# A change to a kernel

A Trainium2 kernel in raw Bass. Each change is traced through the code before it is run; then its result is given, and at the end why.

## The inputs

From the reference program:

~~~python
kernel_name = 'mk_flamingo_gated_d4_seqx_r8_97fbf6'
~~~

The reference program's inputs, by name, type and shape:

~~~text
x: float32 [2, 512, 128]
ctx_1024: float32 [2, 77, 128]
mask_1x1xSxS2_bk1: bool [1, 1, 512, 77]
mask_BxSx1_ik1: int32 [2, 512, 1]
g_xattn: float32 [4]
g_ffn: float32 [4]
L0_xattn_Wq: float32 [128, 128]
L0_xattn_Wk: float32 [128, 128]
L0_xattn_Wv: float32 [128, 128]
L0_xattn_Wp: float32 [128, 128]
L0_xattn_bp: float32 [128]
L0_xattn_lq1: float32 [4]
L0_xattn_lk1: float32 [4]
L0_xattn_lq2: float32 [4]
L0_xattn_lk2: float32 [4]
L0_xattn_subln_w: float32 [8]
L0_ffn_router_w: float32 [128, 8]
L0_ffn_w1: float32 [8, 128, 512]
L0_ffn_w2: float32 [8, 512, 128]
L1_xattn_Wq: float32 [128, 128]
L1_xattn_bq: float32 [128]
L1_xattn_Wk: float32 [128, 128]
L1_xattn_bk: float32 [128]
L1_xattn_Wv: float32 [128, 128]
L1_xattn_bv: float32 [128]
L1_xattn_Wo: float32 [128, 128]
L1_xattn_bo: float32 [128]
L1_ffn_W_r: float32 [128, 128]
L1_ffn_W_k: float32 [128, 128]
L1_ffn_W_v: float32 [128, 128]
L1_ffn_mu_r: float32 [128]
L1_ffn_mu_k: float32 [128]
L2_xattn_Wq: float32 [128, 128]
L2_xattn_bq: float32 [128]
L2_xattn_Wk: float32 [128, 128]
L2_xattn_bk: float32 [128]
L2_xattn_Wv: float32 [128, 128]
L2_xattn_bv: float32 [128]
L2_xattn_Wo: float32 [128, 128]
L2_xattn_bo: float32 [128]
L2_ffn_router_w: float32 [8, 128]
L2_ffn_router_bias: float32 [8]
L2_ffn_sw1: float32 [128, 256]
L2_ffn_sw3: float32 [128, 256]
L2_ffn_sw2: float32 [256, 128]
L2_ffn_ew1: float32 [8, 128, 128]
L2_ffn_ew2: float32 [8, 128, 128]
L3_xattn_Wq: float32 [128, 128]
L3_xattn_bq: float32 [128]
L3_xattn_Wk: float32 [128, 128]
L3_xattn_bk: float32 [128]
L3_xattn_Wv: float32 [128, 128]
L3_xattn_bv: float32 [128]
L3_xattn_Wo: float32 [128, 128]
L3_xattn_bo: float32 [128]
L3_ffn_mosa_router_w: float32 [128, 8]
L3_ffn_mosa_wqkv: float32 [128, 8, 192]
L3_ffn_mosa_wo: float32 [512, 128]
L3_ffn_dense_wqkv: float32 [128, 8, 192]
L3_ffn_dense_wo: float32 [512, 128]
~~~

## The kernel

This version passes the check below. Parts that the changes do not touch are left out, as marked.

~~~python
from contextlib import ExitStack
import numpy as np
import concourse.bass as bass
from concourse import mybir
F32 = mybir.dt.float32
I32 = mybir.dt.int32
U8 = mybir.dt.uint8
ALU = mybir.AluOpType
ACT = mybir.ActivationFunctionType
AX = mybir.AxisListType
D = 128
B = 2
T = 512
N = B * T
NT = N // 128
TB = T // 128
SK = 77
E = 8
CAP = N // E
F = 512
EPS = 1e-5
BIG = 3.0e38
NEG = -1.0e30
LAMBDA_INIT = 0.8 - 0.6 * float(np.exp(-0.3 * 4))
ATTN = [dict(layer=0, nsub=4, nh=8, qd=32, scale=0.5),
# ... lines 26 to 30 left out
KBANK = [4, 7, 6]
VBANK = [(6, 6), (2, 4), (2, 3)]
PREFETCHED = (1, 5, 7)
def centre_bank(i, b):
    return 5 if b and i in PREFETCHED else 2 * b
NHD = 8
HP = 64
ROT = 32
SEL = T // 8
FIRST_SPARSE = 4
SPARSE = [(0, "columns"), (0, "ranks")]
# ... lines 42 to 44 left out
SLOTS = SPARSE[:2] + [(0, None)] * 2 + SPARSE[2:16] + [(0, "y")] + SPARSE[16:]
def made(b, s):
    return SPARSE.index((b, s)) + 1
def pair_bank(r, j):
    return j if r < 2 else (4, 5, 4)[j]
ORDER = (3, 2, 0, 1)
GROUPS = [(4, [(3, 0), (3, 1), (3, 2), (3, 3)]), (5, [(2, 0), (2, 1), (2, 2), (0, 0)]), (1, [(1, 0), (1, 1)])]
def slot(u, j):
    n = 3 * (u - FIRST_SPARSE) + j
    return SLOTS[n] if 0 <= n < len(SLOTS) else (0, None)
def pool_tiles(c):
    return [0, 1, 2, 3] if c["layer"] == 2 else [0, 2]
TURNED_BANK = [0, 1, 4, 5, 2]
def signals(c):
    units = B * c["nsub"]
    parts = units * len(c["chunks"])
    first = B if c["layer"] == 0 else 0
    return dict(q_zeroed=1, keys=1, k_placed=1, values=B, v_placed=B, query=B if c["layer"] == 0 else units, q_placed=units,
                k_built=units, scores=units * TB, left=len(pool_tiles(c)) * units,
                max_taken=len(pool_tiles(c)) * units, diffs=(TB - len(pool_tiles(c))) * units,
                pool_diffs=len(pool_tiles(c)) * units, exps=units * TB,
                turned_keys=parts, even=units * ((len(c["chunks"]) + 1) // 2), odd=units * (len(c["chunks"]) // 2),
                weighed=units, o_taken=units,
                rms_eps=first, rms_r=first, rms_done=first, turned=B, att_done=B, projected=B, y_placed=B)
def tile_done(a, name, u, t):
    tiles = pool_tiles(ATTN[a])
    if name == "diffs":
        tiles = [k for k in range(TB) if k not in tiles]
    return before(a, name) + len(tiles) * u + tiles.index(t) + 1
def copied(a, u, j):
    c, side = ATTN[a], "odd" if j % 2 else "even"
    per = (len(c["chunks"]) + 1 - j % 2) // 2
    return before(a, side) + per * u + j // 2 + 1
POOL_SET = dict(ones=11, iota=12, mbias=13, mask3=14, last=17)
def before(a, name):
    return sum(signals(c)[name] for c in ATTN[:a])
def columns(*widths):
    at, out = 0, {}
    for name, w in widths:
        out[name] = (at, at + w)
        at += w
    out["_"] = at
    return out
CONST = columns(("ident", 128), ("center", 128), ("tri", 128), ("ones", 128), ("mean", 1),
# ... lines 89 to 92 left out
COLS = columns(("g", 8), ("lq1", 4), ("lk1", 4), ("lq2", 4), ("lk2", 4), ("subln", 1), ("bp", 1),
               ("bv2", 1), ("bv3", 1), ("bo1", 1), ("bo2", 1), ("bo3", 1), ("bq1", 1), ("mur", 1), ("muk", 1),
               ("bq2", 2), ("bk2", 2), ("bq3", 2), ("bk3", 2), ("rbias", 64))
ROWS = columns(("bk1", 128), ("bv1", 128))
def constants():
    c = np.zeros((128, CONST["_"]), np.float32)
    p = np.arange(128)
    def put(name, a):
        lo, hi = CONST[name]
        c[:a.shape[0], lo:hi] = a.reshape(a.shape[0], -1)
# ... lines 103 to 109 left out
    put("firstw", np.tile(8.0 - np.arange(8), (128, 8)))
    put("slot0", np.tile(CAP * np.arange(8.0), (128, 8)))
# ... lines 112 to 123 left out
    def put3(name, a):
        lo, hi = CONST3[name]
        d[:a.shape[0], lo:hi] = a.reshape(a.shape[0], -1)
# ... lines 127 to 136 left out
    put3("iota64", np.tile(np.arange(64.0), (128, 1)))
    return {"const": c, "const3": d}
def build(nc, A, out):
    with ExitStack() as ctx:
        sems = {}
        def S(name):
            if name not in sems:
                sems[name] = ctx.enter_context(nc.semaphore(name))
            return sems[name]
        def sb(name, shape, dt=F32):
            return ctx.enter_context(nc.sbuf_tensor(name, shape, dt))
        PS = ctx.enter_context(nc.psum_tensor("PS", [128, 8, 512], F32))
# ... lines 149 to 151 left out
        rows = sb("rows", [1, ROWS["_"]])
# ... lines 153 to 162 left out
        sw13 = sb("sw13", [128, 2, 256])
# ... lines 164 to 174 left out
        def C(name, p=128):
            lo, hi = CONST[name]
            return cst[0:p, lo:hi]
        def C3(name, p0=0, p=128):
            lo, hi = CONST3[name]
            return cst3[p0:p, lo:hi]
        def V(name, p=128, j=None):
            lo, hi = COLS[name]
            return cols[0:p, lo:hi] if j is None else cols[0:p, lo + j:lo + j + 1]
        def R(name):
            lo, hi = ROWS[name]
            return rows[0:1, lo:hi]
        ident = C("ident")
# ... lines 188 to 199 left out
        KA = [keys[:, :].rearrange("p (b s k) -> p b s k", b=B, s=4),
              keys[:, 0:keys_cut].rearrange("p (b s k) -> p b s k", b=B, s=2),
              keys[:, keys_cut:keys_cut + 4 * 4 * SK].rearrange("p (b s k) -> p b s k", b=B, s=2)]
        VD = [keys[:, n * 768:(n + 1) * 768] for n in range(6)] + [mask3f[:, 0:768], ctxf[:, 0:768]]
        va8 = sb("va8", [128, B, 2, 5, 72])
        VA = [va8, va8, sb("va16", [128, B, 2, 3, 68])]
        PTB = sb("PTB", [128, 8, T])
        QA = PTB[:].rearrange("p (b s) t -> p b s t", b=B)
        mx = sb("mx", [128, 2, 8])
        PT = sb("PT", [128, 4, T])
        OT = sb("OT", [128, B, 2, T])
        G = OT[:].rearrange("p b z t -> p b (z t)")
# ... lines 212 to 214 left out
        att = sb("att", [128, B, T])
# ... lines 216 to 220 left out
        htok = sb("htok", [128, NT, 128])
        htokf = htok[:].rearrange("p n f -> p (n f)")
        WQ = [[wlate[:, t * 616:(t + 1) * 616] for t in range(3)] + [xc[:].rearrange("p b t -> p (b t)")[:, 0:616]],
              [wmoe[:, E * F + t * 616:E * F + (t + 1) * 616] for t in range(4)]]
        WQ = [WQ[0], WQ[1], WQ[1]]
        WK = [[PT[:, j, :] for j in range(4)] + [htokf[:, 0:T]], [PT[:, j, :] for j in range(4)] + [pool_iota[:, 0:T]]]
        WK = [WK[0], WK[1], WK[1]]
# ... lines 228 to 237 left out
        rt = sb("rt", [128, 10, 64])
        QK = [wmoe[:, 0:4 * T].rearrange("p (j t) -> p j t", j=4),
              wmoe[:, 4 * T:8 * T].rearrange("p (j t) -> p j t", j=4), PTB[:, 4:8]]
        AVT = wmoe[:, 8 * T:16 * T].rearrange("p (b n t) -> p b n t", b=B, n=4)
        GT = [sq[:, 0, :], sq[:, 1, :], xc[:, 0, :], xc[:, 1, :]]
# ... lines 243 to 252 left out
        PQ = [eo[:].rearrange("p a f -> p (a f)")[:, 0:128], kvm[:].rearrange("p b f -> p (b f)"), ctxf[:, 768:768 + 384],
# ... lines 254 to 290 left out
        def arrived(eng, *names):
            for n in sorted({lot[name] for name in names}):
                eng.wait_ge(S(f"loaded_{n}"), 16 * len(loads[n]))
        class Chain:
            def __init__(self, eng, name):
                self.eng, self.name, self.n = eng, name, 0
            def __call__(self, ins):
                self.n += 1
                ins.then_inc(S(self.name), 1)
                self.eng.wait_ge(S(self.name), self.n)
        xb = [x[:, b * T:(b + 1) * T] for b in range(B)]
        @block.tensor
        def _(pe):
            def mm(o, l, r, start=True, stop=True):
                return nc.tensor.matmul(o, l, r, start=start, stop=stop, skip_group_check=True)
            def ln_centre(i, b):
                if i > 0:
                    pe.wait_ge(S("x_ready"), 2 * i + b - 1)
                elif b == 0:
                    arrived(pe, "xT", "const")
                mm(PS[:, centre_bank(i, b), :], C("center"), xb[b]).then_inc(S("ln_centered"), 1)
            def ln_variance(i, b):
                pe.wait_ge(S("ln_act"), 2 * (2 * i + b) + 1)
                for t in range(TB):
                    last = mm(PS[:, 2 * b + 1, t:t + 1], sq[:, b, t * 128:(t + 1) * 128], C("mean"))
                last.then_inc(S("ln_var"), 1)
            def ln_spread(i, b):
                pe.wait_ge(S("ln_rstd"), 2 * i + b + 1)
                for t in range(TB):
                    last = nc.tensor.transpose(PS[:, 2 * b + 1, t * 128:(t + 1) * 128],
                                               rstd[:, b, t:t + 1].to_broadcast([128, 128]), ident)
                last.then_inc(S("ln_bcast"), 1)
            def layernorm(i):
                for part in (ln_centre, ln_variance, ln_spread):
                    for b in range(B):
                        part(i, b)
# ... lines 327 to 344 left out
            def attention(a, i, w):
# ... lines 346 to 406 left out
                def weigh(u, j):
                    b, s = units[u]
                    m = chunks[j][1]
                    pe.wait_ge(s_("odd" if j % 2 else "even"), copied(a, u, j))
                    if j == 0 and u > 0:
                        pe.wait_ge(s_("o_taken"), before(a, "o_taken") + u)
                    width = 64 + nh
                    for t in range(TB):
                        last = mm(PS[:, 6, t * width:(t + 1) * width], WK[a][j][0:m, t * 128:(t + 1) * 128],
                                  VA[a][0:m, b, s % 2, j, :], start=(j == 0 and t == 0), stop=(j == len(chunks) - 1))
                    if j == len(chunks) - 1:
                        last.then_inc(s_("weighed"), 1)
                def turn(b):
                    if a == 0:
                        pe.wait_ge(s_("rms_done"), b + 1)
                    pe.wait_ge(s_("o_taken"), before(a, "o_taken") + nsub * (b + 1))
                    if b == 1:
                        pe.wait_ge(s_("y_placed"), before(a, "y_placed") + 1)
                    for t in range(TB):
                        last = nc.tensor.transpose(PS[:, 7, t * 128:(t + 1) * 128], OT[:, b, 0, t * 128:(t + 1) * 128],
                                                   ident)
                    last.then_inc(s_("turned"), 1)
                def project(b):
                    pe.wait_ge(s_("att_done"), before(a, "att_done") + b + 1)
                    mm(PS[:, 7, :], w[:, 3, :], att[:, b, :]).then_inc(s_("projected"), 1)
                def ending(b):
                    if a == 0 and b == 0:
                        for _ in range(3):
                            yield lambda: None
                    yield lambda: turn(b)
                    yield lambda: project(b)
                todo = []
                def step():
                    if todo:
                        todo.pop(0)()
# ... lines 442 to 470 left out
            def moe():
# ... lines 472 to 488 left out
                mm(PS[:, 7, 0:64], C("tri"), rt[:, 3, :], stop=False)
                mm(PS[:, 7, 0:64], C("ones"), rt[:, 4, :], start=False).then_inc(S("moe_cum"), 1)
                for t in range(NT):
                    pe.wait_ge(S("moe_G"), t + 1)
# ... lines 493 to 511 left out
                def up(e):
                    if e >= 2:
                        pe.wait_ge(S("moe_gelu"), e - 1)
                    for f in range(4):
                        last = mm(PS[:, 4 + e % 2, f * 128:(f + 1) * 128], w1[:, e, f * 128:(f + 1) * 128],
                                  ein[:, e * CAP:(e + 1) * CAP])
                    last.then_inc(S("moe_up"), 1)
                def down(e):
                    pe.wait_ge(S("moe_gelu"), e + 1)
                    if e >= 2:
                        pe.wait_ge(S("moe_eo"), e - 1)
                    for f in range(4):
                        last = mm(PS[:, 6 + e % 2, 0:128], hid[:, e % 2, f * 128:(f + 1) * 128], w2[:, e, f, :],
                                  start=(f == 0), stop=(f == 3))
                    last.then_inc(S("moe_down"), 1)
                def combine(e):
                    pe.wait_ge(S("moe_eo"), e + 1)
                    pe.wait_ge(S("moe_GT"), e + 1)
                    for k in range(2):
                        last = mm(PS[:, 2 + k, :], eo[:, e % 2, :], G[:, e % 2, k * 512:(k + 1) * 512],
                                  start=(e == 0), stop=(e == E - 1))
                    last.then_inc(S("moe_combined"), 1)
# ... lines 534 to 541 left out
            def linear():
# ... lines 543 to 564 left out
                for b in range(B):
                    pe.wait_ge(S("lin_rec"), b + 1)
                    for t in range(TB):
                        last = nc.tensor.transpose(PS[:, 2 * b + 1, t * 128:(t + 1) * 128],
                                                   xc[:, b, t * 128:(t + 1) * 128], ident)
                    last.then_inc(S("lin_bcast"), 1)
                for b in range(B):
                    pe.wait_ge(S("lin_att"), b + 1)
                    mm(PS[:, 6 + b, :], wa1[:, 3, :], att[:, b, :]).then_inc(S("lin_proj"), 1)
            def rwkv():
                layernorm(3)
                arrived(pe, "wf1")
                for b in range(B):
                    pe.wait_ge(S("mix_in"), 2 * b + 1)
                    mm(PS[:, 4 + 2 * b, :], wf1[:, 0, :], xc[:, b, :]).then_inc(S("mix_up"), 1)
                    pe.wait_ge(S("mix_in"), 2 * b + 2)
                    mm(PS[:, 5 + 2 * b, :], wf1[:, 1, :], sq[:, b, :]).then_inc(S("mix_up"), 1)
                for b in range(B):
                    pe.wait_ge(S("mix_k2"), b + 1)
                    mm(PS[:, 2 * b, :], wf1[:, 2, :], att[:, b, :]).then_inc(S("mix_v"), 1)
            def experts():
                arrived(pe, "sw13", "sw2", "ew1", "ew2")
                def ups(n):
                    j, b = divmod(n, 2)
                    if n >= 2:
                        pe.wait_ge(S("ex_act"), n - 1)
                        pe.wait_ge(S("ex_prod"), n - 1)
                    if j < 2:
                        mm(PS[:, 2 + n % 2, :], sw13[:, 0, j * 128:(j + 1) * 128], h[b]).then_inc(S("ex_up"), 1)
                        mm(PS[:, 4 + n % 2, :], sw13[:, 1, j * 128:(j + 1) * 128], h[b]).then_inc(S("ex_up"), 1)
                    else:
                        e = j - 2
                        mm(PS[:, 2 + n % 2, :], ew1[:, e, :], h[b]).then_inc(S("ex_up"), 1)
                        for t in range(TB):
                            at = (b * TB + t) * 8 + e
                            last = nc.tensor.transpose(PS[:, 4 + n % 2, t * 128:(t + 1) * 128],
                                                       rt[:, 9, at:at + 1].to_broadcast([128, 128]), ident)
                        last.then_inc(S("ex_up"), 1)
                def downs(n):
                    j, b = divmod(n, 2)
                    pe.wait_ge(S("ex_prod"), n + 1)
                    w = sw2[:, j, :] if j < 2 else ew2[:, j - 2, :]
                    mm(PS[:, b, :], w, PTB[:, n % 4, :], start=(j == 0), stop=(j == 9)).then_inc(S("ex_down"), 1)
                def logits(b):
                    for t in range(TB):
                        n = b * TB + t
                        last = mm(PS[:, 6, n * 8:n * 8 + 8], h[b][:, t * 128:(t + 1) * 128], rw0[:, 8:16])
                    return last
                pe.wait_ge(S("ln_h"), 2 * 5 + 1)
                ln_centre(5, 1)
                logits(0)
                ln_variance(5, 1)
                ups(0)
                ln_spread(5, 1)
                pe.wait_ge(S("ln_h"), 2 * 5 + 2)
                logits(1).then_inc(S("ex_logits"), 1)
                for n in range(1, 21):
                    if n == 4:
                        pe.wait_ge(S("ex_comb"), 1)
                    if n < 20:
                        ups(n)
                    downs(n - 1)
            def final_layer():
                arrived(pe, "const3", "wd")
                def prepare(r, j):
                    b, p = divmod(r, 4)
                    mm(PS[:, pair_bank(r, j), :], wd[:, p * 384 + j * 128:p * 384 + (j + 1) * 128],
                       h[b]).then_inc(S("d_pair"), 1)
                def router(b):
                    mm(PS[0:8, 4 + b, :], rw0[:, 16:24], h[b]).then_inc(S("sp_router"), 1)
                    for t in range(TB):
                        last = nc.tensor.transpose(PS[:, 6 + b, t * 128:(t + 1) * 128], h[b][:, t * 128:(t + 1) * 128],
                                                   ident)
                    last.then_inc(S("sp_tokens"), 1)
                def values(n):
                    b, t = divmod(n, TB)
                    mm(PS[:, 6 + n % 2, :], h[b][:, t * 128:(t + 1) * 128], wd[:, 1536:2048]).then_inc(S("d_values"), 1)
                def scores(u, t):
                    r, z = divmod(u, 2)
                    if u == 0:
                        pe.wait_ge(S("d_first"), 2)
                        pe.wait_ge(S("d_raw"), 8)
                        pe.wait_ge(S("d_swap"), 8)
                    else:
                        pe.wait_ge(S("d_roped"), 2 * (r + 1))
                        if t == 1:
                            pe.wait_ge(S("d_turned"), 3 * u)
                    mm(PS[:, t, (3 - t) * 128:512], QK[r % 3][0:64, z, t * 128:(t + 1) * 128],
                       QK[r % 3][0:64, 2 + z, 0:(t + 1) * 128]).then_inc(S("d_scores"), 1)
                def turn(u, n):
                    pe.wait_ge(S("d_exps"), TB * u + (1, 3, 4)[n])
                    r, z = divmod(u - 1, 2)
                    if n == 0:
                        if u == 0:
# ... lines 659 to 663 left out
                    elif n == 1:
                        if u > 0 and z == 0:
                            pe.wait_ge(S("d_raw"), 4 * min(r + 3, NU // 2))
                        elif u > 0 and r > 0:
# ... lines 668 to 673 left out
                def weigh(u, k):
                    b, hd = divmod(u, NHD)
                    pe.wait_ge(S("d_turned"), 3 * u + (3, 3, 2, 1)[k])
                    if k == 3 and u > 0:
                        pe.wait_ge(S("d_taken"), u)
                        pe.wait_ge(S("d_den"), u)
                    at = hd // 2 * 192 + hd % 2 * 64
                    mm(PS[:, 6, k * 128:512], VD[b * TB + k][:, at:at + 128], PTB[:, k, k * 128:512],
                       start=(k == 3), stop=(k == 0)).then_inc(S("d_weighed"), 1)
                def dens(p):
                    pe.wait_ge(S("d_turned"), 3 * min(2 * p + 4, NU) - 2)
                    if p == NU // 2 - 1:
                        pe.wait_ge(S("d_den"), NU)
                    for t in range(TB):
                        last = mm(PS[:, 4, 2 * t:2 * t + 2], dend[:, p % 2, t * 128:(t + 1) * 128], ident[:, 0:128:64])
                    last.then_inc(S("d_dens"), 1)
                def spread(p):
                    pe.wait_ge(S("d_wide"), p + 1)
                    pe.wait_ge(S("d_turned"), 3 * min(2 * p + 4, NU) - 1)
                    for t in range(TB):
                        last = nc.tensor.transpose(PS[:, 5, t * 128:(t + 1) * 128], wide[:, t * 128:(t + 1) * 128], ident)
                    last.then_inc(S("d_spread"), 1)
# ... lines 696 to 758 left out
                NU = B * NHD
# ... lines 760 to 785 left out
                for n in (6, 7):
                    pe.wait_ge(S("d_v_placed"), n - 1)
                    values(n)
                pe.wait_ge(S("d_v_placed"), NT)
                pe.wait_ge(S("pool_set"), POOL_SET["last"])
                for u in range(NU):
# ... lines 792 to 833 left out
        def _(act):
            A_ = nc.scalar.activation
            def ln_squares(i, b):
                act.wait_ge(S("ln_centered"), 2 * i + b + 1)
                A_(sq[:, b, :], PS[:, centre_bank(i, b), :], ACT.Square).then_inc(S("ln_act"), 1)
                nc.scalar.copy(xc[:, b, :], PS[:, centre_bank(i, b), :]).then_inc(S("ln_act"), 1)
            def layernorm(i):
                for b in range(B):
                    ln_squares(i, b)
# ... lines 843 to 858 left out
            def attention(a, i, qbias):
# ... lines 860 to 878 left out
                def root(b):
                    act.wait_ge(s_("rms_eps"), b + 1)
                    A_(rmsr[:, b, :, :], rms[:, b, :].rearrange("p (t n) -> p t n", t=TB), ACT.Sqrt).then_inc(s_("rms_r"), 1)
                def project(b):
                    act.wait_ge(s_("projected"), before(a, "projected") + b + 1)
                    A_(yb[:, b, :], PS[:, 7, :], ACT.Identity,
                       bias=V("bp") if a == 0 else small[:, 11 + a:12 + a]).then_inc(s_("y_placed"), 1)
                todo = []
                def step():
                    if todo:
                        todo.pop(0)()
                nothing = lambda: None
                def out(u, t):
                    if a != 1:
                        n = TB * u + t
                        nb = c["rows"] // 308
                        act.wait_ge(s_("scores"), before(a, "scores") + n + 1)
                        nc.scalar.copy(WQ[a][t][:, 0:c["rows"]].rearrange("p (j n) -> p j n", j=nb),
                                       PS[:, 2 * (n % 2):2 * (n % 2) + nb, 0:308]).then_inc(s_("left"), 1)
                def weights(u, t):
                    name = "pool_diffs" if t in pool_tiles(c) else "diffs"
                    act.wait_ge(s_(name), tile_done(a, name, u, t))
                    tile = WQ[a][t][:, 0:c["rows"]]
                    A_(tile, tile, ACT.Exp, scale=c["scale"]).then_inc(s_("exps"), 1)
                def unit_weights(u):
                    out(u, 0)
                    weights(u, 0)
                    out(u, 2)
                    for t in range(1, TB):
                        weights(u, t)
                unit_weights(0)
                for u, (b, s) in enumerate(units):
                    for j in range(1, len(chunks), 2):
                        m = chunks[j][1]
                        g = u * len(chunks) + j
                        act.wait_ge(s_("turned_keys"), before(a, "turned_keys") + g + 1)
                        nc.scalar.copy(WK[a][j][0:m, :], PS[0:m, TURNED_BANK[j], :]).then_inc(s_("odd"), 1)
                    if u + 1 < len(units):
                        unit_weights(u + 1)
# ... lines 918 to 929 left out
            def moe():
                ln_squares(1, 1)
                for b in range(B):
                    act.wait_ge(S("moe_logits"), b + 1)
                    nc.scalar.copy(htok[:, b * TB:(b + 1) * TB, :],
                                   PS[:, 4 + b, :].rearrange("p (t f) -> p t f", t=TB)).then_inc(S("moe_htok"), 1)
                act.wait_ge(S("moe_diff"), 1)
                A_(rt[:, 2, :], rt[:, 1, :], ACT.Exp).then_inc(S("moe_exp"), 1)
                context(1, "bk2", ACT.Identity, "bo2")
                context(2, "bk3", ACT.Tanh, "bo3")
                act.wait_ge(S("moe_slots"), 1)
                for k in range(2):
                    nc.scalar.copy(destb[:, k * 512:(k + 1) * 512], PS[:, 4 + k, :]).then_inc(S("moe_bcopied"), 1)
                act.wait_ge(S("moe_slots"), 2)
                for k in range(2):
                    nc.scalar.copy(gateb[:, k * 512:(k + 1) * 512], PS[:, 6 + k, :]).then_inc(S("moe_bcopied"), 1)
                for e in range(E):
                    act.wait_ge(S("moe_up"), e + 1)
# ... lines 948 to 950 left out
            def linear():
                layernorm(2)
                for b in range(B):
                    act.wait_ge(S("lin_num"), b + 1)
                    nc.scalar.copy(yb[:, b, :], PS[:, 2 * b, :]).then_inc(S("lin_numc"), 1)
                for b in range(B):
                    act.wait_ge(S("lin_proj"), b + 1)
                    act.wait_ge(S("lin_att"), b + 1)
                    A_(yb[:, b, :], PS[:, 6 + b, :], ACT.Identity, bias=V("bo1")).then_inc(S("lin_y"), 1)
            def rwkv():
                layernorm(3)
                for b in range(B):
                    act.wait_ge(S("mix_up"), 2 * b + 1)
                    A_(yb[:, b, :], PS[:, 4 + 2 * b, :], ACT.Sigmoid).then_inc(S("mix_act"), 1)
                    act.wait_ge(S("mix_up"), 2 * b + 2)
                    A_(PTB[:, b, :], PS[:, 5 + 2 * b, :], ACT.Relu).then_inc(S("mix_act"), 1)
            def experts():
                ln_squares(5, 1)
                act.wait_ge(S("ex_logits"), 1)
                A_(rt[:, 0, :], PS[:, 6, 0:64], ACT.Sigmoid).then_inc(S("ex_sig"), 1)
                for n in range(20):
                    act.wait_ge(S("ex_up"), 2 * n + 1)
                    if n >= 4:
                        act.wait_ge(S("ex_prod"), n - 3)
                    A_(PTB[:, 4 + n % 4, :], PS[:, 2 + n % 2, :],
                       ACT.Silu if n < 4 else ACT.Gelu).then_inc(S("ex_act"), 1)
            def final_layer():
                def pair(r, j):
                    act.wait_ge(S("d_pair"), 3 * r + j + 1)
                    if r >= 3:
                        act.wait_ge(S("d_scores"), 2 * TB * (r - 2))
                    for z in range(2):
                        nc.scalar.copy(QK[r % 3][0:64, 2 * j + z, :],
                                       PS[64 * z:64 * z + 64, pair_bank(r, j), :]).then_inc(S("d_raw"), 1)
                def router(b):
                    act.wait_ge(S("sp_router"), b + 1)
                    nc.scalar.copy(wk[32 * b:32 * b + 8, :], PS[0:8, 4 + b, :]).then_inc(S("sp_work"), 1)
                    act.wait_ge(S("sp_tokens"), b + 1)
                    nc.scalar.copy(htok[:, b * TB:(b + 1) * TB, :],
                                   PS[:, 6 + b, :].rearrange("p (t f) -> p t f", t=TB)).then_inc(S("sp_htok"), 1)
                def values(n):
                    act.wait_ge(S("d_values"), n + 1)
                    nc.scalar.copy(VD[n].rearrange("p (q c d) -> p q c d", q=4, c=3)[:, :, 0:3:2, :],
                                   PS[:, 6 + n % 2, :].rearrange("p (q c d) -> p q c d", q=4, c=2)
                                   ).then_inc(S("d_v_placed"), 1)
                def exps(u, *tiles):
                    for t in tiles:
                        act.wait_ge(S("d_max"), TB * u + ORDER.index(t) + 1)
                        A_(PQ[t], PS[:, t, (3 - t) * 128:512], ACT.Exp, scale=HP ** -0.5,
                           bias=mxd[:, u % 2, t:t + 1]).then_inc(S("d_exps"), 1)
                def sparse(b, s):
                    if s in ("gather", "v", "weights", "sums") or s and s[:4] == "turn":
                        out, p = {"gather": (xg, 128), "v": (spv[:, 0, :], 64), "weights": (spv[:, 1, :], 64),
                                  "sums": (spo, 64)}.get(s) or (GT[int(s[4:])], 128)
                        act.wait_ge(S("sp_product"), made(b, s))
                        nc.scalar.copy(out, PS[0:p, 7, :]).then_inc(S("sp_taken"), 1)
                    elif s == "qk":
                        act.wait_ge(S("sp_product"), made(b, s))
                        nc.scalar.copy(sqk[:, 0, :], PS[0:64, 7, :])
                        nc.scalar.copy(sqk[:, 1, :], PS[64:128, 7, :]).then_inc(S("sp_taken"), 1)
                    elif s == "swapped":
                        act.wait_ge(S("sp_product"), made(b, s))
# ... lines 1013 to 1016 left out
                NU = B * NHD
# ... lines 1018 to 1030 left out
                for u in range(NU):
# ... lines 1032 to 1036 left out
                    nc.scalar.copy(PTB[:, 0:3, 256:384], PS[:, 5, 0:384].rearrange("p (k q) -> p k q", k=3))
                    nc.scalar.copy(PTB[:, 0, 0:128], PS[:, 5, 384:512]).then_inc(S("d_turned"), 1)
                    act.wait_ge(S("d_groups"), 3 * u + 3)
                    nc.scalar.copy(PTB[:, 0:2, 128:256],
# ... lines 1041 to 1072 left out
        def _(dve):
            link = Chain(dve, "dve_own")
            v = nc.vector
            def ln_eps(i, b):
                dve.wait_ge(S("ln_var"), 2 * i + b + 1)
                v.tensor_scalar(veps[:, b, :], PS[:, 2 * b + 1, 0:TB], EPS, None, ALU.add).then_inc(S("ln_veps"), 1)
            def ln_scale(i, b):
                k = 2 * i + b + 1
                dve.wait_ge(S("ln_bcast"), k)
                dve.wait_ge(S("ln_act"), 2 * k)
                v.tensor_tensor(h[b], xc[:, b, :], PS[:, 2 * b + 1, :], ALU.mult).then_inc(S("ln_h"), 1)
            def layernorm(i):
                for part in (ln_eps, ln_scale):
                    for b in range(B):
                        part(i, b)
            def widen(dst, src, width):
                n = src.shape[2]
                return v.tensor_copy(dst.rearrange("p (t n w) -> p t n w", t=TB, n=n),
                                     src.unsqueeze(3).to_broadcast([128, TB, n, width]))
            def residual(b, gate):
                v.scalar_tensor_tensor(xb[b], yb[:, b, :], tg[:, gate:gate + 1], xb[b], ALU.mult,
                                       ALU.add).then_inc(S("x_ready"), 1)
# ... lines 1095 to 1112 left out
            def attention(a, i, layer):
# ... lines 1114 to 1126 left out
                    tile = view(WQ[a][t][:, 0:c["rows"]])
# ... lines 1128 to 1166 left out
                def mean_squares(b):
                    dve.wait_ge(s_("o_taken"), nsub * (b + 1))
                    link(v.tensor_tensor(OT[:, b, 1, :], OT[:, b, 0, :], OT[:, b, 0, :], ALU.mult))
                    link(v.tensor_reduce(rms[:, b, :], OT[:, b, 1, :].rearrange("p (n f) -> p n f", f=8), AX.X, ALU.add))
                    link(v.tensor_scalar(rms[:, b, :], rms[:, b, :], 1.0 / 8.0, EPS, ALU.mult, ALU.add))
                    v.reciprocal(rms[:, b, :], rms[:, b, :]).then_inc(s_("rms_eps"), 1)
                def scale(b):
                    dve.wait_ge(s_("rms_r"), b + 1)
                    sums = OT[:, b, 0, :].rearrange("p (n f) -> p n f", f=8)
                    v.tensor_tensor(sums, sums, rmsr[:, b, :, :].rearrange("p t n -> p (t n)").unsqueeze(2)
                                    .to_broadcast([128, 64, 8]), ALU.mult).then_inc(s_("rms_done"), 1)
                def place(b):
                    dve.wait_ge(s_("turned"), before(a, "turned") + b + 1)
                    if a == 0:
                        ins = v.tensor_scalar(att[:, b, :], PS[:, 7, :], small[:, 5:6], None, ALU.mult)
                    else:
                        ins = v.tensor_copy(att[:, b, :], PS[:, 7, :])
                    ins.then_inc(s_("att_done"), 1)
                def add(b):
                    dve.wait_ge(s_("y_placed"), before(a, "y_placed") + b + 1)
                    if a == 2:
                        link(v.tensor_tensor(yb[:, b, :], yb[:, b, :], mask3f[:, b * T:(b + 1) * T], ALU.mult))
                    residual(b, layer)
                todo = []
                def step():
                    if todo:
                        todo.pop(0)()
# ... lines 1194 to 1224 left out
            def first_max(vals, out_, tmp, m):
                v3 = lambda t: t.rearrange("p (t e) -> p t e", e=8)
                link(v.tensor_reduce(m, v3(vals), AX.X, ALU.max))
                link(v.tensor_tensor(v3(tmp), v3(vals), m.unsqueeze(2).to_broadcast([128, 8, 8]), ALU.is_equal))
                link(v.tensor_tensor(tmp, tmp, C("firstw"), ALU.mult))
                link(v.tensor_reduce(m, v3(tmp), AX.X, ALU.max))
                link(v.tensor_tensor(v3(out_), v3(tmp), m.unsqueeze(2).to_broadcast([128, 8, 8]), ALU.is_equal))
            v3 = lambda t: t.rearrange("p (t e) -> p t e", e=8)
            def moe():
# ... lines 1234 to 1260 left out
                for t in range(NT):
# ... lines 1262 to 1265 left out
                    v.tensor_scalar(G[:, t % 2, :], pool_iota[:], r8t[:, 5, t:t + 1], None,
                                    ALU.is_equal).then_inc(S("moe_G"), 1)
                dve.wait_ge(S("moe_gathered"), NT)
                for k in range(2):
                    v.tensor_copy(ein[:, k * 512:(k + 1) * 512], PS[:, k, :]).then_inc(S("moe_ein"), 1)
# ... lines 1271 to 1283 left out
            def linear():
# ... lines 1285 to 1291 left out
                v.tensor_tensor(kvm[:], PS[:, 5, 0:256].rearrange("p (b f) -> p b f", b=B),
                                C("block8").unsqueeze(1).to_broadcast([128, B, 128]), ALU.mult)
                v.tensor_tensor(ksh[:], PS[:, 5, 256:288].rearrange("p (b f) -> p b f", b=B),
                                C("head8").unsqueeze(1).to_broadcast([128, B, 16]), ALU.mult).then_inc(S("lin_kvm"), 1)
                for b in range(B):
                    dve.wait_ge(S("lin_q"), b + 1)
# ... lines 1298 to 1304 left out
                for b in range(B):
                    dve.wait_ge(S("lin_bcast"), b + 1)
                    dve.wait_ge(S("lin_numc"), b + 1)
                    v.tensor_tensor(att[:, b, :], yb[:, b, :], PS[:, 2 * b + 1, :], ALU.mult).then_inc(S("lin_att"), 1)
                for b in range(B):
                    dve.wait_ge(S("lin_y"), b + 1)
                    residual(b, 1)
            def rwkv():
                layernorm(3)
                for b in range(B):
                    dve.wait_ge(S("ln_h"), 2 * 3 + b + 1)
                    for mu, dst in ((0, xc), (1, sq)):
                        link(v.tensor_scalar(dst[:, b, :], hp[:, b, 0:T], small[:, 6 + mu:7 + mu], None, ALU.mult))
                        v.scalar_tensor_tensor(dst[:, b, :], h[b], V("mur" if mu == 0 else "muk"), dst[:, b, :],
                                               ALU.mult, ALU.add).then_inc(S("mix_in"), 1)
                for b in range(B):
                    dve.wait_ge(S("mix_act"), 2 * b + 2)
                    v.tensor_tensor(att[:, b, :], PTB[:, b, :], PTB[:, b, :], ALU.mult).then_inc(S("mix_k2"), 1)
                for b in range(B):
                    dve.wait_ge(S("mix_v"), b + 1)
                    link(v.tensor_tensor(yb[:, b, :], yb[:, b, :], PS[:, 2 * b, :], ALU.mult))
                    residual(b, 5)
            def experts():
                ln_eps(5, 1)
                ln_scale(5, 1)
                dve.wait_ge(S("ex_sig"), 1)
                def routing():
                    link(v.tensor_tensor(rt[:, 1, :], rt[:, 0, :], V("rbias"), ALU.add))
                    first_max(rt[:, 1, :], rt[:, 2, :], rt[:, 5, :], r8t[:, 0, :])
                    link(v.scalar_tensor_tensor(rt[:, 1, :], rt[:, 2, :], NEG, rt[:, 1, :], ALU.mult, ALU.add))
                    first_max(rt[:, 1, :], rt[:, 3, :], rt[:, 5, :], r8t[:, 0, :])
                    link(v.tensor_tensor(rt[:, 2, :], rt[:, 2, :], rt[:, 3, :], ALU.add))
                    link(v.tensor_tensor(rt[:, 4, :], rt[:, 2, :], rt[:, 0, :], ALU.mult))
                    link(v.tensor_reduce(r8t[:, 1, :], v3(rt[:, 4, :]), AX.X, ALU.add))
                    link(v.tensor_scalar(r8t[:, 2, :], r8t[:, 1, :], 1e-9, None, ALU.add))
                    link(v.reciprocal(r8t[:, 3, :], r8t[:, 2, :]))
                    link(v.tensor_scalar(r8t[:, 4, :], r8t[:, 1, :], 1e-9, None, ALU.is_gt))
                    link(v.tensor_tensor(r8t[:, 3, :], r8t[:, 3, :], r8t[:, 4, :], ALU.mult))
                    link(v.tensor_scalar(r8t[:, 4, :], r8t[:, 4, :], -0.5, 0.5, ALU.mult, ALU.add))
                    link(v.tensor_tensor(v3(rt[:, 4, :]), v3(rt[:, 4, :]),
                                         r8t[:, 3, :].unsqueeze(2).to_broadcast([128, 8, 8]), ALU.mult))
                    link(v.tensor_tensor(v3(rt[:, 2, :]), v3(rt[:, 2, :]),
                                         r8t[:, 4, :].unsqueeze(2).to_broadcast([128, 8, 8]), ALU.mult))
                    v.tensor_tensor(rt[:, 9, :], rt[:, 4, :], rt[:, 2, :], ALU.add).then_inc(S("ex_comb"), 1)
                routing()
                for n in range(20):
                    dve.wait_ge(S("ex_act"), n + 1)
                    dve.wait_ge(S("ex_up"), 2 * n + 2)
                    if n >= 4:
                        dve.wait_ge(S("ex_down"), n - 3)
                    v.tensor_tensor(PTB[:, n % 4, :], PTB[:, 4 + n % 4, :], PS[:, 4 + n % 2, :],
                                    ALU.mult).then_inc(S("ex_prod"), 1)
                for b in range(B):
                    dve.wait_ge(S("ex_down"), 19 + b)
                    v.scalar_tensor_tensor(xb[b], PS[:, b, :], tg[:, 6:7], xb[b], ALU.mult,
                                           ALU.add).then_inc(S("x_ready"), 1)
            def final_layer():
                v.memset(wk, 0.0).then_inc(S("sp_cleared"), 1)
                def swap(r):
                    dve.wait_ge(S("d_pair"), 3 * r + 3)
                    if r >= 1:
                        dve.wait_ge(S("d_roped"), 2 * r)
                    for j in range(4):
                        v.tensor_tensor(den4[:, j, :], PS[32 * j:32 * j + 32, pair_bank(r, 2), :], C3("ropes", 0, 32),
                                        ALU.mult).then_inc(S("d_swap"), 1)
                def maxima(u, *tiles):
                    for t in tiles:
                        dve.wait_ge(S("d_scores"), TB * u + ORDER.index(t) + 1)
                        link(v.tensor_tensor(PS[:, t, 384:512], PS[:, t, 384:512], C3("causal"), ALU.add))
                        m = mxd[:, u % 2, t:t + 1]
                        link(v.tensor_reduce(m, PS[:, t, (3 - t) * 128:512], AX.X, ALU.max))
                        v.tensor_scalar(m, m, -HP ** -0.5, None, ALU.mult).then_inc(S("d_max"), 1)
                def take(u):
                    b, hd = divmod(u, NHD)
                    mine = slice(64 * (hd % 2), 64 * (hd % 2) + 64)
                    dve.wait_ge(S("d_weighed"), 4 * (u + 1))
                    v.tensor_copy(AVT[mine, b, hd // 2, :], PS[mine, 6, :]).then_inc(S("d_taken"), 1)
                def recip(p):
                    dve.wait_ge(S("d_dens"), p + 1)
                    link(v.reciprocal(recd[:], PS[:, 4, 0:2 * TB].rearrange("p (t n) -> p t n", n=2)))
                    widen(wide, recd[:], 64).then_inc(S("d_wide"), 1)
                def norm(p):
                    b, q = divmod(p, 4)
                    dve.wait_ge(S("d_spread"), p + 1)
                    v.tensor_tensor(AVT[:, b, q, :], AVT[:, b, q, :], PS[:, 5, :], ALU.mult).then_inc(S("d_normed"), 1)
                def top(n):
                    if n == 0:
                        dve.wait_ge(S("sp_work"), 2)
                    link(v.max(m8[:], wk))
                    link(v.match_replace(wk, m8[:], wk, -BIG))
                def one_hots(b):
                    for t in range(TB):
                        at = t * 16 + b * 8
                        v.tensor_tensor(PT[:, t, :].rearrange("p (h s) -> p h s", h=8),
                                        C3("iota64").unsqueeze(1).to_broadcast([128, 8, 64]),
                                        selT[:, 2, at:at + 8].unsqueeze(2).to_broadcast([128, 8, 64]),
                                        ALU.is_equal).then_inc(S("sp_G"), 1)
                h64 = lambda t: t.rearrange("p (h s) -> p h s", h=8)
                def sparse(b, s):
                    def product():
                        dve.wait_ge(S("sp_product"), made(b, s))
# ... lines 1406 to 1470 left out
                NU = B * NHD
# ... lines 1472 to 1532 left out
        def _(pool):
            g = nc.gpsimd
            def layernorm(i):
                for b in range(B):
                    pool.wait_ge(S("ln_veps"), 2 * i + b + 1)
                    g.tensor_tensor(rstd[:, b, :], veps[:, b, :], mhalf[:], ALU.pow).then_inc(S("ln_rstd"), 1)
            def zero_queries(a):
                c = ATTN[a]
                if a > 0:
                    pool.wait_ge(S("ln_rstd"), 8 if a == 1 else 12)
                g.memset(QA if a == 0 else QA[c["qd"]:128, :, 0:c["nsub"]], 0.0).then_inc(S("at_q_zeroed"), 1)
                pool.wait_ge(S("at_q_zeroed"), a + 1)
            def build(a, b):
                c = ATTN[a]
                qd = c["qd"]
                km = C({0: "kmask4", 1: "kmask8", 2: "kmask16"}[a], qd)
                if b == 0:
                    pool.wait_ge(S("at_k_placed"), before(a, "k_placed") + 1)
                for s in range(c["nsub"]):
                    g.tensor_tensor(KA[a][0:qd, b, s, :].rearrange("p (n k) -> p n k", k=SK),
                                    kT[0:qd, s, b * SK:(b + 1) * SK].unsqueeze(1).to_broadcast([qd, c["nh"], SK]),
                                    km.unsqueeze(2).to_broadcast([qd, c["nh"], SK]), ALU.mult).then_inc(S("at_k_built"), 1)
            def differences(a):
                c = ATTN[a]
                for u in range(B * c["nsub"]):
                    for t in pool_tiles(c):
                        tile = WQ[a][t][:, 0:c["rows"]].rearrange("p (n k) -> p n k", k=SK)
                        pool.wait_ge(S("at_max_taken"), tile_done(a, "max_taken", u, t))
                        g.tensor_tensor(tile, tile, mx[:, t % 2, 0:c["nh"]].unsqueeze(2).to_broadcast([128, c["nh"], SK]),
                                        ALU.subtract).then_inc(S("at_pool_diffs"), 1)
            def final_layer():
                layernorm(7)
                def rope(r):
                    qk, swapped = QK[r % 3][0:32], den4[:]
                    if r == 0:
                        qk, swapped = qk[:, 1:4:2, :], den4[:, 1:4:2, :]
                    pool.wait_ge(S("d_raw"), 4 * (r + 1))
                    g.tensor_tensor(qk, qk, C3("ropec", 0, 32).unsqueeze(1).to_broadcast([32, qk.shape[1], T]),
                                    ALU.mult).then_inc(S("d_roped"), 1)
                    pool.wait_ge(S("d_roped"), 2 * r + 1)
                    pool.wait_ge(S("d_swap"), 4 * (r + 1))
                    g.tensor_tensor(qk, qk, swapped, ALU.add).then_inc(S("d_roped"), 1)
                rope(0)
                pool.wait_ge(S("d_roped"), 2)
                for ones in (keys[:, 0:6 * 768], mask3f[:, 0:768], ctxf[:, 0:768]):
                    g.memset(ones.rearrange("p (n d) -> p n d", d=192)[:, :, 64:128], 1.0).then_inc(S("pool_set"), 1)
                pool.wait_ge(S("pool_set"), POOL_SET["last"])
                for r in range(1, B * NHD // 2):
                    rope(r)
            g.memset(keys[:, :], 0.0).then_inc(S("pool_set"), 1)
            g.memset(mhalf[:], -0.5).then_inc(S("pool_set"), 1)
            g.memset(hp[:, :, 0:1], 0.0).then_inc(S("pool_set"), 1)
            pool.wait_ge(S("pool_set"), 3)
            arrived(pool, "const")
            for a, one, nh in ((0, "vone8", 8), (2, "vone16", 4)):
                for b in range(B):
# ... lines 1589 to 1592 left out
            build(0, 0)
            layernorm(0)
            build(0, 1)
            differences(0)
            g.iota(pool_iota[:], [[1, 1024]], base=0, channel_multiplier=0,
                   allow_small_or_imprecise_dtypes=True).then_inc(S("pool_set"), 1)
            layernorm(1)
            for a in (1, 2):
                for b in range(B):
                    build(a, b)
            arrived(pool, "maskq", "mask3")
            g.tensor_scalar(mbias[:], maskq[:], NEG, None, ALU.mult).then_inc(S("pool_set"), 1)
            g.tensor_copy(mask3f[:], mask3).then_inc(S("pool_set"), 1)
            layernorm(2)
            layernorm(3)
            pool.wait_ge(S("x_ready"), 2 * 4)
            zero_queries(1)
            layernorm(4)
            differences(1)
            layernorm(5)
            pool.wait_ge(S("x_ready"), 2 * 6)
            zero_queries(2)
            layernorm(6)
            differences(2)
            final_layer()
def layout(i):
    f = np.float32
    A = {}
    A["xT"] = i["x"].reshape(N, D).T
    c = i["ctx_1024"].transpose(2, 0, 1)
    A["ctx"] = np.tile(c, (1, 1, 8)).reshape(D, -1)
    def pack(*ws):
        return np.concatenate([w for w in ws], 1)
# ... lines 1626 to 1630 left out
    A["w2"] = i["L0_ffn_w2"].reshape(E, 4, 128, D).transpose(2, 0, 1, 3).reshape(128, -1)
    A["sw13"] = pack(i["L2_ffn_sw1"], i["L2_ffn_sw3"])
    A["sw2"] = i["L2_ffn_sw2"].reshape(2, 128, D).transpose(1, 0, 2).reshape(128, -1)
    A["ew1"] = i["L2_ffn_ew1"].transpose(1, 0, 2).reshape(D, -1)
# ... lines 1635 to 1649 left out
    def put(name, a):
        lo, hi = COLS[name]
        cols[:a.shape[0], lo:hi] = a
    put("g", np.tile(np.concatenate([i["g_xattn"], i["g_ffn"]])[None], (128, 1)))
    for n in ("lq1", "lk1", "lq2", "lk2"):
        put(n, np.tile(i["L0_xattn_" + n][None], (128, 1)))
    put("subln", np.tile(i["L0_xattn_subln_w"], 16)[:, None])
# ... lines 1657 to 1663 left out
    put("rbias", np.tile(i["L2_ffn_router_bias"][None], (128, 8)))
# ... lines 1665 to 1668 left out
    A["mask3"] = np.tile(i["mask_BxSx1_ik1"].reshape(1, N), (128, 1))
    A.update(constants())
    return {k_: np.ascontiguousarray(a) for k_, a in A.items()}
def kernel(**inputs):
    import concourse.bacc as _bacc
    from concourse.bass_utils import run_bass_kernel_spmd as _run
    arrays = layout({k: np.asarray(a) for k, a in inputs.items()})
    nc = _bacc.Bacc("TRN2", target_bir_lowering=False, num_devices=1)
    A = {k: nc.dram_tensor(k + "_dram", a.shape, mybir.dt.from_np(a.dtype), kind="ExternalInput").ap()
         for k, a in arrays.items()}
    out = nc.dram_tensor("out_dram", (D, N), F32, kind="ExternalOutput").ap()
    build(nc, A, out)
    r = _run(nc, [{k + "_dram": a for k, a in arrays.items()}], core_ids=[0])
    y = r.results[0]["out_dram"]
    return np.ascontiguousarray(y.T).reshape(B, T, D)
~~~

## The check

Each version is built for the chip and then run in the instruction-level simulator with its race detector on. The run must end, and the outputs must be finite and agree with the reference within bounds. A version can fail by a data race, a semaphore race, a deadlock, NaN or inf, wrong values, a read of memory that it has not written, or a refusal by the build. The simulator fills memory that was never written with NaN and refuses most reads of bytes that still belong to an earlier tile. The race detector takes semaphore waits and drains, with what follows from them, as order. Queue order serves between TensorE's matmuls and transposes, except in the row-tile case below; on another engine it does not order a compute instruction's write after an earlier compute instruction's read, whatever the distance. It also counts as data races, when nothing orders them, two engines on one PSUM bank and 32-partition quadrant, reads included; two matmuls from different row tiles of one tiling mode into one bank and quadrant; and two Pool instructions in which different Q7 cores both read or both write the same 16 partitions, the cores being counted from each operand's start partition. A wait on an engine's compute instruction covers its earlier compute instructions. Most reads of SBUF or PSUM bytes last written under another tensor's name are refused, padding included.

## Change 1, to the kernel above

~~~diff
--- before.py
+++ after.py
@@ -588,18 +588,21 @@
                     j, b = divmod(n, 2)
                     if n >= 2:
                         pe.wait_ge(S("ex_act"), n - 1)
-                        pe.wait_ge(S("ex_prod"), n - 1)
                     if j < 2:
+                        if n >= 2:
+                            pe.wait_ge(S("ex_prod"), n - 1)
                         mm(PS[:, 2 + n % 2, :], sw13[:, 0, j * 128:(j + 1) * 128], h[b]).then_inc(S("ex_up"), 1)
-                        mm(PS[:, 4 + n % 2, :], sw13[:, 1, j * 128:(j + 1) * 128], h[b]).then_inc(S("ex_up"), 1)
+                        mm(PS[:, 4 + n % 2, :], sw13[:, 1, j * 128:(j + 1) * 128], h[b]).then_inc(S("ex_gate"), 1)
                     else:
                         e = j - 2
                         mm(PS[:, 2 + n % 2, :], ew1[:, e, :], h[b]).then_inc(S("ex_up"), 1)
-                        for t in range(TB):
-                            at = (b * TB + t) * 8 + e
-                            last = nc.tensor.transpose(PS[:, 4 + n % 2, t * 128:(t + 1) * 128],
-                                                       rt[:, 9, at:at + 1].to_broadcast([128, 128]), ident)
-                        last.then_inc(S("ex_up"), 1)
+                def shares(n):
+                    for q in range(4):
+                        j, b = divmod(n + q, 2)
+                        rows, e = slice(32 * q, 32 * q + 8), j - 2
+                        pick = ident[rows, 32 * q + e:32 * q + e + 1].to_broadcast([8, 128])
+                        last = mm(PS[:, 4 + q, :], pick, att[rows, b, :])
+                    last.then_inc(S("ex_shares"), 1)
                 def downs(n):
                     j, b = divmod(n, 2)
                     pe.wait_ge(S("ex_prod"), n + 1)
@@ -619,11 +622,18 @@
                 pe.wait_ge(S("ln_h"), 2 * 5 + 2)
                 logits(1).then_inc(S("ex_logits"), 1)
                 for n in range(1, 21):
-                    if n == 4:
-                        pe.wait_ge(S("ex_comb"), 1)
                     if n < 20:
                         ups(n)
                     downs(n - 1)
+                    if n == 4:
+                        pe.wait_ge(S("ex_comb"), 1)
+                        for b in range(B):
+                            for t in range(TB):
+                                last = nc.tensor.transpose(PS[:, 6 + b, t * 128:(t + 1) * 128], htok[:, b * TB + t, :], ident)
+                        last.then_inc(S("ex_comb_turned"), 1)
+                        pe.wait_ge(S("ex_comb_placed"), 2)
+                    if n % 4 == 0 and n < 20:
+                        shares(n)
             def final_layer():
                 arrived(pe, "const3", "wd")
                 def prepare(r, j):
@@ -968,8 +978,14 @@
                 ln_squares(5, 1)
                 act.wait_ge(S("ex_logits"), 1)
                 A_(rt[:, 0, :], PS[:, 6, 0:64], ACT.Sigmoid).then_inc(S("ex_sig"), 1)
+                ups = 0
                 for n in range(20):
-                    act.wait_ge(S("ex_up"), 2 * n + 1)
+                    ups += 1
+                    if n == 4:
+                        act.wait_ge(S("ex_comb_turned"), 1)
+                        for b in range(B):
+                            nc.scalar.copy(att[:, b, :], PS[:, 6 + b, :]).then_inc(S("ex_comb_placed"), 1)
+                    act.wait_ge(S("ex_up"), ups)
                     if n >= 4:
                         act.wait_ge(S("ex_prod"), n - 3)
                     A_(PTB[:, 4 + n % 4, :], PS[:, 2 + n % 2, :],
@@ -1327,8 +1343,9 @@
             def experts():
                 ln_eps(5, 1)
                 ln_scale(5, 1)
-                dve.wait_ge(S("ex_sig"), 1)
                 def routing():
+                    dve.wait_ge(S("ex_sig"), 1)
+                    dve.wait_ge(S("htok_zeroed"), 1)
                     link(v.tensor_tensor(rt[:, 1, :], rt[:, 0, :], V("rbias"), ALU.add))
                     first_max(rt[:, 1, :], rt[:, 2, :], rt[:, 5, :], r8t[:, 0, :])
                     link(v.scalar_tensor_tensor(rt[:, 1, :], rt[:, 2, :], NEG, rt[:, 1, :], ALU.mult, ALU.add))
@@ -1345,15 +1362,21 @@
                                          r8t[:, 3, :].unsqueeze(2).to_broadcast([128, 8, 8]), ALU.mult))
                     link(v.tensor_tensor(v3(rt[:, 2, :]), v3(rt[:, 2, :]),
                                          r8t[:, 4, :].unsqueeze(2).to_broadcast([128, 8, 8]), ALU.mult))
-                    v.tensor_tensor(rt[:, 9, :], rt[:, 4, :], rt[:, 2, :], ALU.add).then_inc(S("ex_comb"), 1)
-                routing()
+                    wide4 = lambda t: v3(t).unsqueeze(2).to_broadcast([128, NT, 4, 8])
+                    v.tensor_tensor(htok[:].rearrange("p n (q r) -> p n q r", q=4)[:, :, :, 0:8], wide4(rt[:, 4, :]),
+                                    wide4(rt[:, 2, :]), ALU.add).then_inc(S("ex_comb"), 1)
                 for n in range(20):
+                    if n == 2:
+                        routing()
                     dve.wait_ge(S("ex_act"), n + 1)
-                    dve.wait_ge(S("ex_up"), 2 * n + 2)
-                    if n >= 4:
+                    if n < 4:
+                        dve.wait_ge(S("ex_gate"), n + 1)
+                        factor = PS[:, 4 + n % 2, :]
+                    else:
+                        dve.wait_ge(S("ex_shares"), n // 4)
                         dve.wait_ge(S("ex_down"), n - 3)
-                    v.tensor_tensor(PTB[:, n % 4, :], PTB[:, 4 + n % 4, :], PS[:, 4 + n % 2, :],
-                                    ALU.mult).then_inc(S("ex_prod"), 1)
+                        factor = PS[:, 4 + n % 4, :]
+                    v.tensor_tensor(PTB[:, n % 4, :], PTB[:, 4 + n % 4, :], factor, ALU.mult).then_inc(S("ex_prod"), 1)
                 for b in range(B):
                     dve.wait_ge(S("ex_down"), 19 + b)
                     v.scalar_tensor_tensor(xb[b], PS[:, b, :], tg[:, 6:7], xb[b], ALU.mult,
@@ -1605,6 +1628,8 @@
             g.tensor_copy(mask3f[:], mask3).then_inc(S("pool_set"), 1)
             layernorm(2)
             layernorm(3)
+            g.memset(htok[:], 0.0).then_inc(S("htok_zeroed"), 1)
+            pool.wait_ge(S("htok_zeroed"), 1)
             pool.wait_ge(S("x_ready"), 2 * 4)
             zero_queries(1)
             layernorm(4)
~~~

### Trace

1. The hunks in order.
- PE `ups`: the `ex_prod` wait now guards only j < 2. The second matmul increments `ex_gate`, and the per-token transposes into banks 4/5 go.
- PE `shares(n)`: four K=8 matmuls from `ident` and `att` rows 32q..32q+7 into banks 4..7, then `ex_shares`.
- PE main loop: at n=4 eight transposes of `htok` into banks 6/7, `ex_comb_turned`, a wait on `ex_comb_placed`; `shares` at n=4, 8, 12, 16.
- ACT: waits `ex_up` by a running count; at n=4 copies banks 6/7 into `att`.
- DVE routing: moved to n=2; it writes `htok` columns 32q+e in place of `rt[:, 9]`.
- DVE products: factor from bank 4+n%2 for n<4, otherwise from 4+n%4.
- Pool: `htok` memset and `htok_zeroed` after `layernorm(3)`.

2. Banks 2/3 without the `ex_prod` wait. `ups(4)` writes bank 2 after `ex_act` >= 3, which is ACT trip 2, the last reader of bank 2. `ups(19)` waits for 18, which is trip 17 on bank 3. DVE never reads 2/3 in this loop. For j < 2, `ups(2)` also writes bank 4 and still waits `ex_prod` >= 1, DVE trip 0. The removed wait protected banks 4/5 only, and `ups` no longer writes those for n >= 4.

3. Counts. `ex_up` rises once per `ups(n)`; ACT waits 1 at n=0, 5 at n=4, 20 at n=19, which agrees with 20 calls. `ex_gate` rises four times, and DVE waits 1..4 for n=0..3. `ex_shares` rises at n=4, 8, 12, 16; DVE waits n//4, that is 1 for 4..7 and 4 for 16..19. `ex_comb_placed` rises twice, both by ACT, and PE waits 2. Each of these semaphores has one incrementing engine.

4. Can routing at n=2 deadlock? DVE trips 0 and 1 need `ex_act` and `ex_gate` 1 and 2, from `ups(0)` and `ups(1)`. PE trip 1 runs `ups(1)` and `downs(0)` (`ex_prod` >= 1). Trip 2 runs `ups(2)`, and `downs(1)` waits 2. Trip 3 runs `ups(3)`, then `downs(2)` waits 3, which follows routing. Routing needs `ex_sig`, given by ACT before its loop, after `logits(1)`; and `htok_zeroed`, given by Pool before its wait on `x_ready` 8. PE trip 4: `ups(4)`, `downs(3)` waits `ex_prod` 4, then `ex_comb`, already given. The transposes release ACT, which has finished trips 0..3 and needs nothing else before the copies. Then `shares(4)`. DVE trip 4 needs `ex_act` 5 (ACT needs `ex_up` 5, given), `ex_shares` 1, `ex_down` 1. PE trip 5: `ups(5)` needs `ex_act` 4, and `downs(4)` needs `ex_prod` 5. Trip 8 runs `ups(8)`, `downs(7)` (`ex_prod` 8), `shares(8)`; DVE trip 8 waits `ex_shares` 2. At n=20 only `downs(19)` runs. No cycle.

5. Does `shares` overwrite a bank in use? `shares(4)` follows `downs(3)`, whose wait `ex_prod` >= 4 covers DVE's reads of banks 4/5. `shares(8)` follows `ex_prod` >= 8, covering products 4..7 on banks 4..7. `shares(16)` follows 16. Between them PE writes only 2/3 and 0/1, so DVE's reads of 4..7 meet no PE write. ACT's reads of 6/7 end before `pe.wait_ge(S("ex_comb_placed"), 2)`.

6. The transposes into 6/7 at n=4: ACT's sigmoid read bank 6; DVE waited `ex_sig` before routing and PE waits `ex_comb`, so the read is ordered. Bank 7's last visible reader is ACT's projection in the previous attention; the `ln_h` wait comes after the residual that waits `y_placed`. The `downs` accumulation lives in banks 0/1, and a `start=True` matmul clears bits only in its own bank, so the open groups survive.

7. Row tiles. Operands start at partitions 0, 32, 64, 96, both `pick` and `att`, with output at partition 0. The Trainium skill's TensorE page allows starts 0/32/64/96 and states that matmuls complete in program order, so one increment on the last is sound. Could two row tiles meet in one bank? Bank 4+q is always written by row tile q in `shares`. The earlier full-height writes of banks 4/5 and 6/7 are separated by the `ex_prod` wait and the `ex_comb_placed` wait. Successive `shares` reuse the same row tile per bank, with DVE between. Closed.

8. Values. `wide4` gives [128, 8, 4, 8] from [128, 8, 1, 8]; the destination is columns 32q+e of block n = b*TB+t. The transpose puts column 32q+e on partition 32q+e, tokens along t*128. ACT stores `att[:, b, :]`. `pick` is a column of the identity block, `ident[32q+k, 32q+e]`, one only at k=e, so each output partition gets `att[32q+e, b, :]`. For n=4 the q values give (j,b) = (2,0), (2,1), (3,0), (3,1); for n=16, j=8 and 9, e=6 and 7. DVE's n reads bank 4+n%4, the same q. The broadcast weight is the same as the old transpose produced. `routing()` reads `rt[:, 4]` and `rt[:, 2]` through `link`, so they are complete.

9. Is the wide add legal? It has three free dimensions per operand (8, 4, 8; input steps 8, 0, 1). The Trainium skill's page on scalar operands names the layout `s3s3d3_tt`, three 3-D patterns; its SBUF page takes the partitions from dim 0 alone. Both inputs are SBUF and start at partition 0. `pick` is a stationary operand with a zero column step; fp32, so no fast weight load is involved.

10. Who wrote `htok` before the transposes? Pool's `memset(htok[:], 0.0)` covers all of it, DVE waits `htok_zeroed` and writes 32 columns per block, and PE waits `ex_comb`. Could the memset hit earlier users? DVE's copies belong to attention 0, ACT's to `moe`, and PE's reads to both; Pool has passed `layernorm(3)`, whose `ln_veps` comes from DVE after its own copies and after PE's `ln_var` of layer 3, later in PE's queue than `moe`. Attention 1's weights use PT, pool_iota and wmoe, not `htok`. The `moe` gather lines are partly left out, but PE queue position covers its reads. The later `sp_htok` copies follow PE's transposes.

11. `att`. ACT writes it after `ex_comb_turned`, which covers PE's earlier projections reading it; DVE's earlier write was awaited by PE through `att_done`. Attention 2 rewrites `att` from DVE after DVE waited `ex_down` 20, later than all `shares`. `rt[:, 9]` has no other printed reader. ACT's PTB writes still wait `ex_prod` n-3, and DVE's PTB writes still wait `ex_down` n-3.

12. Weighing. The riskiest new access is the four row-tiled matmuls into banks 4..7, one of them starting at partition 96; `downs(n-1)`'s `pe.wait_ge(S("ex_prod"), n + 1)` closes the bank reuse, and the one-bank-per-row-tile layout closes the tile clash. A remaining doubt is a builder restriction on start 96, which no printed line shows. The forecast is a pass.

Verdict before the run: it passes the check (chance of passing: 84 in 100).

### Result

The version passed the check. It also gave the right result on a Trainium2 chip.

## Why change 1 passed

A near version failed with a data race:

~~~text
RaceCondition: Serialization hazard (Pool instruction with Q7 core 4 writing SBUF partitions 64-79 then Pool instruction with Q7 core 0 writing SBUF partitions 64-79): the earlier instruction is Pool instruction #61 and engine Pool is only synchronized with Pool instructions through #60 when the current instruction issues; two Q7 cores both reading, or both writing, the same 16 SBUF partitions at the same time can corrupt data and hang the Pool engine (seen on trn2 hardware). Make the Pool engine wait for the earlier instruction's completion before it issues the current one.
Earlier instruction:
[cut]
~~~

From that version to this one:

~~~diff
--- before.py
+++ after.py
@@ -1630,4 +1630,5 @@
             layernorm(3)
             g.memset(htok[:], 0.0).then_inc(S("htok_zeroed"), 1)
+            pool.wait_ge(S("htok_zeroed"), 1)
             pool.wait_ge(S("x_ready"), 2 * 4)
             zero_queries(1)
~~~

The easiest place to break is the new Pool memset in hunk 6. `g.memset(htok[:], 0.0)` starts at partition 0, so core 4 writes partitions 64-79. The next Pool instruction is the memset in `zero_queries(1)`, on `QA[c["qd"]:128, ...]`. The entry of `ATTN` that gives `qd` is left out, but the message has core 0 writing 64-79, so the second operand starts at 64. The message's later part is cut, but no other Pool instruction fits: right after this memset `pool.wait_ge(S("at_q_zeroed"), a + 1)` waits for it, and so covers the `htok` memset for all later ones.

The two tiles share no bytes. The rule, stated by the message, is that two Q7 cores may not both write the same 16 partitions at once. The GPSIMD page adds that consecutive Pool instructions are no barrier between cores.

The waits already present do not cover the new memset. `pool.wait_ge(S("ln_rstd"), 8 if a == 1 else 12)` reaches only the last pow of `layernorm(3)`, which fits "only synchronized with Pool instructions through #60". `pool.wait_ge(S("x_ready"), 2 * 4)` does not help, since DVE first waits on `htok_zeroed` later, in `routing()`. The memset is #61.

The one differing line, `pool.wait_ge(S("htok_zeroed"), 1)`, waits for #61 before the next Pool instruction issues. Before the change, the `ln_rstd` wait was enough there. The passing version also gave the right result on a chip.

The trace in hindsight. The pass was reached without closing the hazard that the near version hit: step 1 lists the Pool memset and `htok_zeroed`, and step 10 asks only about users of `htok`'s bytes. It does not ask which Q7 cores the next Pool instruction puts on the same partitions, and never tests the added Pool wait. Steps 3, 4, 5 and 7 (counts, deadlock, bank reuse, row tiles) carry the rest.

The result settles step 12's doubt about start partition 96, and step 9's about the wide add: both were accepted by the build, and the chip gave the right result. Step 10 leaned on `moe` lines partly left out; the passing run showed no race there.

To carry over. When a Pool instruction is inserted before another whose operand starts at a different partition, check that Pool waits for the inserted instruction's own completion, even when their tiles share no bytes; an older wait may cover only earlier ones.
